# A change to a kernel

A Trainium2 kernel in raw Bass. Each change is traced through the code before it is run; then its result is given, and at the end why.

## The inputs

The reference program's inputs, by name, type and shape:

~~~text
L0_attn_x: float32 [1, 2048, 512]
L0_attn_W_DQ: float32 [128, 512]
L0_attn_W_UQ: float32 [2048, 128]
L0_attn_W_QR: float32 [1024, 128]
L0_attn_W_DKV: float32 [128, 512]
L0_attn_W_UK: float32 [2048, 128]
L0_attn_W_UV: float32 [2048, 128]
L0_attn_W_KR: float32 [64, 512]
L0_attn_W_O: float32 [512, 2048]
L0_ffn_weight: float32 [512, 512]
L0_ffn_lora_A: float32 [8, 16, 512]
L0_ffn_lora_B: float32 [8, 512, 16]
L0_ffn_router_w: float32 [8, 512]
~~~

## The kernel

This version passes the check below. Parts that the changes do not touch are left out, as marked.

~~~python
from contextlib import ExitStack
import concourse.bass as bass
from concourse import mybir
from concourse.alu_op_type import AluOpType as ALU
ACT = mybir.ActivationFunctionType
AX = mybir.AxisListType
F32 = mybir.dt.float32
F32R = mybir.dt.float32r
P = 128
SEQ = 2048
DIM = 512
KC = DIM // P
TILES = SEQ // P
HEADS = 16
LAT = 128
ROT = 64
HALF = ROT // 2
EXPERTS, RANK = 8, 16
ER = EXPERTS * RANK
# ... lines 20 to 25 left out
GROUP = 4
GROUPS = TILES // GROUP
GT = GROUP * P
# ... lines 29 to 34 left out
C_ALL = C_KR + 2 * ROT
SMALL = C_Q - C_A
COUPLES = TILES // 2
CT = 2 * P
UNITS = 2 * COUPLES
UHEADS = HEADS // 2
HQ = UHEADS * CT
HW = HQ // 2
# ... lines 43 to 45 left out
def since(eng, sem, count):
    if not isinstance(count, int) or count > 0:
        eng.wait_ge(sem, count)
def raw(ap):
    return ap.bitcast(F32)
class Persistent:
    def __init__(self, nc, ctx):
        def sb(name, shape, dt):
            return ctx.enter_context(nc.sbuf_tensor(name, shape, dt))
        self.cos = sb("cos", [P, SEQ + CT], F32)
        self.sin = sb("sin", [P, SEQ + CT], F32)
        self.absorb_h = sb("absorb_h", [P, HQ], F32R)
        self.absorb_l = sb("absorb_l", [P, HQ], F32R)
        self.qr_h = sb("qr_h", [P, 2 * GT], F32R)
        self.qr_l = sb("qr_l", [P, 2 * GT], F32R)
# ... lines 61 to 64 left out
class Top:
    def __init__(self, nc, ctx):
        with ExitStack() as lent:
            self.q_h, self.q_l, self.rot_hh, self.rot_l0 = (
                lent.enter_context(nc.sbuf_tensor(name, [P, HQ], F32R, side="right"))
                for name in ("q_h0", "q_l0", "rot_hh0", "rot_l0"))
            self.total = lent.enter_context(nc.sbuf_tensor("total0", [P, HQ], F32, side="right"))
        self.wo = ctx.enter_context(nc.sbuf_tensor("wo", [P, HEADS, DIM], F32, side="right"))
        self.uv = ctx.enter_context(nc.sbuf_tensor("uv", [P, HEADS, LAT], F32, side="right"))
def prepare(nc, keep, x, w_all, w_uq, w_uk, w_qr, lora_b, cos, sin, keys, values, linear, turned_out):
    ctx = ExitStack()
    with ctx:
        def sb(name, shape, dt=F32):
            return ctx.enter_context(nc.sbuf_tensor(name, shape, dt))
        def ps(name, shape):
            return ctx.enter_context(nc.psum_tensor(name, shape, F32))
        def sem(name):
            return ctx.enter_context(nc.semaphore(name))
        x_all = sb("x_all", [P, TILES, DIM])
        w_stage = sb("w_stage", [P, KC, C_ALL])
        w_h = sb("w_h", [P, KC, C_ALL], F32R)
        w_l = sb("w_l", [P, KC, C_ALL], F32R)
        xn = sb("xn", [P, GROUP, DIM])
        y = sb("y", [P, GROUP, DIM])
        qr_stage = sb("qr_stage", [P, 2 * GT])
        b_stage = sb("b_stage", [P, DIM])
        b_h = sb("b_h", [P, DIM], F32R)
        b_l = sb("b_l", [P, DIM], F32R)
        xt_h = sb("xt_h", [P, KC, GT], F32R)
        xt_l = sb("xt_l", [P, KC, GT], F32R)
# ... lines 95 to 99 left out
        weighted = sb("weighted", [P, GROUP, ER])
        rot_a = sb("rot_a", [P, GT])
        rot_b = sb("rot_b", [P, GT])
        ident = sb("ident", [P, P])
# ... lines 104 to 112 stand in the diff
        r1 = sb("r1", [P, GROUP])
        rt = [sb(f"rt{n}", [P, GROUP, EXPERTS]) for n in range(5)]
        rw = sb("rw", [P, GROUP, EXPERTS])
# ... lines 116 to 132 stand in the diff
        turn_used = sem("turn_used")
        worked = sem("worked")
        work_high = sem("work_high")
        work_used = sem("work_used")
        based = sem("based")
# ... lines 138 to 143 stand in the diff
        rope_s = sem("rope_s")
        r_scored = sem("r_scored")
        r_read = sem("r_read")
# ... lines 147 to 154 stand in the diff
        ROPE = 5
        KEY_STORES = 5
# ... lines 157 to 173 stand in the diff
                             raw(value_out[:, :, :])).then_inc(values_out, 16)
                sp.wait_ge(rope_s, ROPE * (g + 1))
                out = keys[bass.ds(g * GROUP, GROUP), :, :]
                sp.dma_start(out[:, :, 0:2 * P].rearrange("a p n -> p a n"),
                             raw(key_out[:, :, 0:2 * P])).then_inc(keys_out, 16)
                for n in range(4):
                    rows = out[:, (n // 2) * ROT:(n // 2 + 1) * ROT, 2 * P:SK].rearrange("a (f e) n -> e f a n", e=2)
                    sp.dma_start(rows[n % 2], raw(key_out[n * HALF:(n + 1) * HALF, :, 2 * P:SK])).then_inc(keys_out, 16)
                sp.wait_ge(y_done, GROUP * (g + 1))
                sp.dma_start(linear[bass.ds(g * GROUP, GROUP), :, :].rearrange("a p n -> p a n"),
                             y[:, :, :]).then_inc(y_out, 16)
            for n in range(2):
                sp.wait_ge(r_step, 4 * n + 4)
                sp.dma_start(turned_out[n].rearrange("w p n -> p w n"),
                             raw(rot_hl[n]).rearrange("p w e n -> p w (e n)")).then_inc(turned_stored, 16)
            sp.wait_ge(turned_stored, 32)
            sp.wait_ge(keys_out, 16 * KEY_STORES * GROUPS)
            for s in (values_out, y_out):
                sp.wait_ge(s, 16 * GROUPS)
        @block.gpsimd
        def _(pool):
            nc.gpsimd.memset(ident[:, :], 0.0).then_inc(cleared, 1)
            nc.gpsimd.memset(keep.causal[:, :], 1.0).then_inc(cleared, 1)
            nc.gpsimd.memset(keep.strip[:, :], 0.0).then_inc(cleared, 1)
            nc.gpsimd.memset(eps[:, :], EPS).then_inc(constants, 1)
            for e in range(EXPERTS):
                nc.gpsimd.memset(order[:, e:e + 1], float(EXPERTS - e)).then_inc(constants, 1)
            for t in (keep.cos, keep.sin, raw(keep.cq_h[:, :]), raw(keep.cq_l[:, :])):
                nc.gpsimd.memset(t[:, SEQ:SEQ + CT], 0.0).then_inc(constants, 1)
            pool.wait_ge(cleared, 3)
            nc.gpsimd.affine_select(out=ident[:, :], in_=ident[:, :], compare_op=ALU.not_equal, fill=1.0,
                                    base=0, pattern=[[-1, P]], channel_multiplier=1).then_inc(constants, 1)
            nc.gpsimd.affine_select(out=keep.causal[:, :], in_=keep.causal[:, :], compare_op=ALU.is_ge, fill=0.0,
                                    base=0, pattern=[[1, CT]], channel_multiplier=-1).then_inc(constants, 1)
            nc.gpsimd.memset(keep.strip[:, UHEADS - 1:UHEADS], 1.0).then_inc(constants, 1)
# ... lines 209 to 220 stand in the diff
                since(pe, turn_used, n + a - 1)
                for c in range(KC):
                    mm = pe.transpose(turn_ps[:, a % 2, c * P:(c + 1) * P], xn[:, a, c * P:(c + 1) * P], ident[:, :])
                mm.then_inc(turned, 1)
            for a in range(GROUP):
                turn_x(a, 0, 0)
            def rotary(n, banks):
                for m in range(4):
                    w, out = slice((4 * n + m) * P, (4 * n + m + 1) * P), banks[:, m // 2, (m % 2) * CT:(m % 2 + 1) * CT]
                    pe.matmul(out, keep.qr_h[:, w], keep.cq_h[:, 0:CT], start=True, stop=False)
# ... lines 231 to 237 stand in the diff
                    n = 0
                    for c in range(KC):
                        for xs, ws in ((xt_h, w_h), (xt_l, w_h), (xt_h, w_l)):
                            mm = pe.matmul(work_ps[:, a % 2, 0:SMALL], xs[:, c, a * P:(a + 1) * P],
                                           ws[:, c, C_A:C_Q], start=(n == 0), stop=(n == 3 * KC - 1))
                            n += 1
                    mm.then_inc(worked, 1)
                for k, col in enumerate((C_KV, C_Q, C_KR)):
                    pe.wait_ge(work_used, WORK * g + GROUP + k - 1)
                    n = 0
                    for c in range(KC):
                        for ws, xs in ((w_h, xt_h), (w_l, xt_h), (w_h, xt_l)):
                            mm = pe.matmul(work_ps[:, (GROUP + k) % 2, :], ws[:, c, col:col + P], xs[:, c, :],
# ... lines 251 to 261 stand in the diff
                    for c in range(KC):
                        for xs, ws in ((xt_h, w_h), (xt_l, w_h), (xt_h, w_l)):
                            mm = pe.matmul(base_ps[:, a, :], xs[:, c, a * P:(a + 1) * P], ws[:, c, 0:DIM],
                                           start=(n == 0), stop=False)
                            n += 1
                mm.then_inc(based, 1)
                if not last:
# ... lines 269 to 274 stand in the diff
                for a in range(GROUP):
                    pe.wait_ge(turn_used, n0 + a - 1)
                    pe.transpose(turn_ps[:, a % 2, 0:P], weighted[:, a, :], ident[:, :]).then_inc(turned, 1)
                for a in range(GROUP):
                    pe.wait_ge(turn_used, n0 + a + 1)
                    pe.matmul(base_ps[:, a, :], turn_h[:, a, :], b_h[:, :], start=False, stop=False)
# ... lines 281 to 313 stand in the diff
                    nc.scalar.copy(value_out[:, a, 0:P], work_ps[:, a % 2, C_KV - C_A:SMALL]).then_inc(work_high, 1)
                act.wait_ge(router_x, g + 1)
                nc.scalar.activation(rt[1][:, :, :], rt[0][:, :, :], ACT.Exp).then_inc(router_e, 1)
                since(act, keys_out, 16 * KEY_STORES * g)
                act.wait_ge(worked, WORK * g + GROUP + 1)
                nc.scalar.copy(key_out[:, :, 0:P],
# ... lines 320 to 325 stand in the diff
                        turn_x(a, TURN * g + GROUP)
                n0 = TURN * g + (GROUP if last else 2 * GROUP)
                for a in range(GROUP):
                    act.wait_ge(turned, n0 + a + 1)
                    nc.scalar.copy(turn_h[:, a, :], turn_ps[:, a % 2, 0:P]).then_inc(turn_high, 1)
                since(act, y_out, 16 * g)
# ... lines 332 to 364 stand in the diff
                                        moments[:, bass.ds(t, 1), 0], rstd[:, bass.ds(t, 1)],
                                        ALU.subtract, ALU.mult).then_inc(norm_done, 1)
            def turn_x(a, n):
                dve.wait_ge(turn_high, n + a + 1)
# ... lines 369 to 380 stand in the diff
                    nc.vector.tensor_tensor(value_out[:, a, P:SV], work_ps[:, a % 2, C_KV - C_A:SMALL],
                                            value_out[:, a, 0:P], ALU.subtract).then_inc(work_used, 1)
                shape = [P, GROUP, EXPERTS]
                logits = small[:, :, ER:ER + EXPERTS]
                ranks = order[:, :].unsqueeze(1).to_broadcast(shape)
                most = r1[:, :].unsqueeze(2).to_broadcast(shape)
                key, expo, first, second, rest = rt[0], rt[1], rt[2], rt[3], rt[4]
                step = [0]
                def then(ins):
                    step[0] += 1
                    ins.then_inc(router_s, 1)
                    dve.wait_ge(router_s, ROUTER * g + step[0])
                dve.wait_ge(work_used, WORK * g + GROUP)
                then(nc.vector.tensor_reduce(r1[:, :], logits, AX.X, ALU.max))
                nc.vector.tensor_tensor(rt[0][:, :, :], logits, most, ALU.subtract).then_inc(router_x, 1)
                then(nc.vector.tensor_tensor(first[:, :, :], logits, most, ALU.is_equal))
                then(nc.vector.tensor_tensor(second[:, :, :], first[:, :, :], ranks, ALU.mult))
                then(nc.vector.tensor_reduce(r1[:, :], second[:, :, :], AX.X, ALU.max))
                then(nc.vector.tensor_tensor(first[:, :, :], second[:, :, :], most, ALU.is_equal))
                then(nc.vector.scalar_tensor_tensor(out=rest[:, :, :], in0=first[:, :, :], scalar=-3.0e38, in1=logits,
                                                    op0=ALU.mult, op1=ALU.add))
                then(nc.vector.tensor_reduce(r1[:, :], rest[:, :, :], AX.X, ALU.max))
                then(nc.vector.tensor_tensor(second[:, :, :], rest[:, :, :], most, ALU.is_equal))
                then(nc.vector.tensor_tensor(rest[:, :, :], second[:, :, :], ranks, ALU.mult))
                then(nc.vector.tensor_reduce(r1[:, :], rest[:, :, :], AX.X, ALU.max))
                then(nc.vector.tensor_tensor(second[:, :, :], rest[:, :, :], most, ALU.is_equal))
                then(nc.vector.tensor_tensor(rest[:, :, :], first[:, :, :], second[:, :, :], ALU.add))
                dve.wait_ge(router_e, g + 1)
                then(nc.vector.tensor_tensor(rest[:, :, :], rest[:, :, :], expo[:, :, :], ALU.mult))
# ... lines 410 to 417 stand in the diff
                    rw[:, :, :].rearrange("p a e -> p (a e)").unsqueeze(2).to_broadcast([P, GROUP * EXPERTS, RANK]),
                    ALU.mult).then_inc(weighted_done, 1)
                assert step[0] == ROUTER
                dve.wait_ge(work_high, (WORK - 1) * g + GROUP + 1)
                nc.vector.tensor_tensor(key_out[:, :, P:2 * P], work_ps[:, 0, :].rearrange("p (a t) -> p a t", a=GROUP),
                                        key_out[:, :, 0:P], ALU.subtract).then_inc(work_used, 1)
# ... lines 424 to 429 stand in the diff
                nc.vector.tensor_tensor(rot_b[0:ROT, :], work_ps[ROT:P, 0, :], keep.sin[ROT:P, bass.ds(g * GT, GT)],
                                        ALU.mult).then_inc(work_used, 1)
                dve.wait_ge(work_used, WORK * (g + 1))
                nc.vector.tensor_tensor(rot_a[0:HALF, :], rot_a[0:HALF, :], rot_b[0:HALF, :],
                                        ALU.subtract).then_inc(rope_s, 1)
                nc.vector.tensor_tensor(rot_a[HALF:ROT, :], rot_a[HALF:ROT, :], rot_b[HALF:ROT, :],
                                        ALU.add).then_inc(rope_s, 1)
                dve.wait_ge(rope_s, ROPE * g + 3)
                turned_keys = rot_a[0:ROT, :].rearrange("p (a t) -> p a t", a=GROUP)
                nc.vector.tensor_copy(key_out[0:ROT, :, 2 * P:SK], turned_keys).then_inc(rope_s, 1)
# ... lines 440 to 452 stand in the diff
                    nc.vector.tensor_tensor(turn_l[:, a, :], turn_ps[:, a % 2, 0:P], turn_h[:, a, :],
                                            ALU.subtract).then_inc(turn_used, 1)
            def turn_queries(n, banks):
                dve.wait_ge(r_scored, n + 1)
                cos, sin = (w[:, 0:CT].unsqueeze(1).to_broadcast([P, 2, CT]) for w in (keep.cos, keep.sin))
                even, odd = (banks[:, eo, :].rearrange("p (g t) -> p g t", g=2) for eo in range(2))
                for out, rows, angle in zip(prod, (even, odd, even, odd), (cos, sin, sin, cos)):
                    nc.vector.tensor_tensor(out.rearrange("p (g t) -> p g t", g=2), rows, angle, ALU.mult).then_inc(r_read, 1)
                dve.wait_ge(r_read, 4 * n + 4)
                nc.vector.tensor_tensor(rot_f[:, 0, :], prod[0], prod[1], ALU.subtract).then_inc(r_step, 1)
                nc.vector.tensor_tensor(rot_f[:, 1, :], prod[2], prod[3], ALU.add).then_inc(r_step, 1)
                dve.wait_ge(r_step, 4 * n + 2)
                nc.vector.tensor_copy(rot_hl[n][:, 0, :, :], rot_f[:, :, :]).then_inc(r_step, 1)
# ... lines 466 to 476 stand in the diff
        self.couple, self.par = couple, par
        self.added = added
        self.n = 2 * couple + par
        last = isinstance(couple, int) and couple == COUPLES - 1
        self.has_next = not (last and par == 1)
        self.has_second = not last
# ... lines 483 to 509 left out
    before = PAIRS - 4 * COUPLES
# ... lines 511 to 513 left out
def attend(nc, keep, top, keys, values, turned, w_uv, w_o, heads_out, sums_out):
    ctx = ExitStack()
    with ctx:
        def sb(name, shape, dt=F32):
            return ctx.enter_context(nc.sbuf_tensor(name, shape, dt))
        def sem(name):
            return ctx.enter_context(nc.semaphore(name))
# ... lines 521 to 525 left out
        rot_l0 = [top.rot_l0, sb("rot_l01", [P, HQ], F32R)]
# ... lines 527 to 537 left out
        zeroed = sem("zeroed")
# ... lines 539 to 543 left out
        high_done = sem("high_done")
# ... lines 545 to 563 left out
        def one_of(ap, n):
            return ap[bass.ds(n, 1), :, :].rearrange("a p n -> (a p) n")
        def gather(eng, n, par, signal):
            mine = turned[bass.ds(n, 1), :, :, :]
            for to, rows, part in ((rot_hh, 0, 0), (rot_hh, ROT, 0), (rot_l0, 0, 1)):
                eng.dma_start(raw(to[par][rows:rows + ROT, :]).rearrange("r (q n) -> r q n", q=4),
                               mine[:, part, :, :].rearrange("a (q f) (e n) -> (f e) (a q) n", q=4, e=2)).then_inc(signal, 16)
        @block.sync
        def _(sp):
            loads_before = sp.alloc_register("loads_before")
            def pair(t, unit, k, slot, kind, prev):
# ... lines 575 to 578 left out
                since(sp, scored, 2 * (t - 1))
                since(sp, keys_in, loaded)
                sp.dma_start(raw(key_slot[slot][:, :]), one_of(keys, k)).then_inc(keys_in, 16)
                since(sp, weighed, 2 * (t - 1))
                since(sp, values_in, loaded)
                sp.dma_start(raw(value_slot[slot][:, :]), one_of(values, k)).then_inc(values_in, 16)
            sweep(sp, pair)
            sp.wait_ge(heads_stored, 16 * UNITS)
            sp.wait_ge(sums_stored, 16 * UNITS)
# ... lines 588 to 593 stand in the diff
                pool.wait_ge(sums_read, n + 1)
                pool.dma_start(one_of(sums_out, n), sums[:, :]).then_inc(sums_stored, 16)
            queries = pool.alloc_register("queries")
            pool.reg_mov(queries, 3)
            def during(n, par, first=False, has_next=True, has_second=True):
                if has_next:
                    since(pool, passed, 16 * n)
# ... lines 601 to 603 left out
                if not first:
                    store(n - 1)
                if has_second:
                    pool.wait_ge(r_step, 4 * n + 4)
                    pool.dma_start(turned[bass.ds(n + 2, 1), :, :, :].rearrange("a w p n -> p (a w) n"),
                                   raw(rot_hl[:, :, :, :]).rearrange("p w e n -> p w (e n)")).then_inc(passed, 16)
            during(0, 0, first=True)
# ... lines 611 to 619 left out
            pool.dma_start(top.uv[:, :, :], w_uv.rearrange("p (h l) -> p h l", h=HEADS)).then_inc(weights_in, 16)
            store(UNITS - 1)
        @block.tensor
        def _(pe):
            def latent(couple, heads, half):
                tokens = bass.ds(couple * CT, CT)
                for h in range(HH):
                    head = heads * UHEADS + half * HH + h
                    w, out = slice(head * P, (head + 1) * P), score_ps[:, half, h * CT:(h + 1) * CT]
                    pe.matmul(out, keep.absorb_h[:, w], keep.cq_h[:, tokens], start=True, stop=False)
                    pe.matmul(out, keep.absorb_h[:, w], keep.cq_l[:, tokens], start=False, stop=False)
                    mm = pe.matmul(out, keep.absorb_l[:, w], keep.cq_h[:, tokens], start=False, stop=True)
                mm.then_inc(q_scored, 1)
            def rotary(couple, heads):
                tokens = bass.ds(couple * CT, CT)
                for n in range(4):
# ... lines 636 to 639 left out
                    mm = pe.matmul(out, keep.qr_l[:, w], keep.cq_h[:, tokens], start=False, stop=True)
                mm.then_inc(r_scored, 1)
            def sum_up(par, out):
                for h in range(UHEADS):
                    mm = pe.matmul(out, keep.strip[:, UHEADS - 1 - h:2 * UHEADS - 1 - h],
                                   total[par][:, h * CT:(h + 1) * CT], start=(h == 0), stop=(h == UHEADS - 1))
                mm.then_inc(summed_up, 1)
            def scores(half, par, slot, kind):
# ... lines 648 to 653 left out
                for c in range(1 if kind == LATE else 2):
# ... lines 655 to 659 left out
                    mm = pe.matmul(out, key_rot, columns(rot_l0[par], c), start=False, stop=True)
                mm.then_inc(scored, 1)
            def weigh(t, half, slot, kind, last):
                pe.wait_ge(split, 2 * t + half + 1)
                high, low = value_slot[slot][:, 0:P], value_slot[slot][:, P:SV]
                first = kind == CORNER
                for c in range(2):
                    out = out_ps[:, 2 * half + c, :]
                    cols = slice(c * 512, (c + 1) * 512)
                    p_h, p_l = prob_h[half][:, cols], prob_l[half][:, cols]
                    if kind == LATE:
                        out = out.rearrange("p (h t) -> p h t", t=CT)[:, :, P:CT]
                        cols = slice(c * 256, (c + 1) * 256)
# ... lines 673 to 675 left out
                    mm = pe.matmul(out, low, p_h, start=False, stop=last)
                mm.then_inc(weighed, 1)
# ... lines 678 to 719 left out
            pe.wait_ge(zeroed, 2)
# ... lines 721 to 728 left out
        def _(act):
            def latent_high(unit, par, half):
                act.wait_ge(q_scored, 2 * unit + half + 1)
                nc.scalar.copy(q_h[par][:, half * HW:(half + 1) * HW], score_ps[:, half, :]).then_inc(q_high, 1)
# ... lines 733 to 737 left out
            def read_sums(n, bank):
                act.wait_ge(summed_up, n + 1)
                since(act, sums_stored, 16 * n)
                nc.scalar.copy(sums[:, :], bank[0:UHEADS, 0:CT]).then_inc(sums_read, 1)
            def pair(t, unit, k, slot, kind, prev):
# ... lines 743 to 751 left out
                def high(half):
                    act.wait_ge(clipped, 2 * t + half + 1)
                    since(act, weighed, 2 * t + half - 1)
                    nc.scalar.copy(prob_h[half][:, 0:width], prob[half][:, 0:width]).then_inc(high_done, 1)
                def begin(half):
                    since(act, summed_up, n - 1)
                    act.wait_ge(clipped, 2 * t + half + 1)
                    nc.scalar.copy(total[par][:, half * HW:(half + 1) * HW], prob[half][:, :]).then_inc(begun, 1)
# ... lines 760 to 790 left out
        def _(dve):
            def latent_low(unit, par, half):
                dve.wait_ge(q_high, 2 * unit + half + 1)
                cols = slice(half * HW, (half + 1) * HW)
                nc.vector.tensor_tensor(q_l[par][:, cols], score_ps[:, half, :], q_h[par][:, cols],
                                        ALU.subtract).then_inc(q_split, 1)
            def turn(n, couple):
# ... lines 798 to 801 left out
                for out, rows, angle in zip(prod, (even, odd, even, odd), (cos, sin, sin, cos)):
                    nc.vector.tensor_tensor(out[:, :].rearrange("p (g t) -> p g t", g=2), rows, angle,
                                            ALU.mult).then_inc(r_read, 1)
            def turned_split(n):
                dve.wait_ge(r_read, 4 * n + 4)
                nc.vector.tensor_tensor(rot_f[:, 0, :], prod[0][:, :], prod[1][:, :], ALU.subtract).then_inc(r_step, 1)
                nc.vector.tensor_tensor(rot_f[:, 1, :], prod[2][:, :], prod[3][:, :], ALU.add).then_inc(r_step, 1)
                since(dve, passed, 16 * n)
# ... lines 810 to 812 left out
                nc.vector.tensor_tensor(rot_hl[:, 1, :, :], rot_f[:, :, :], rot_hl[:, 0, :, :],
                                        ALU.subtract).then_inc(r_step, 1)
            def pair(t, unit, k, slot, kind, prev):
                n, par = unit.n, unit.par
                tokens = P if kind == LATE else CT
                for half in range(2):
# ... lines 819 to 823 left out
                    else:
# ... lines 825 to 827 left out
                        nc.vector.tensor_tensor(masked, masked, keep.causal[:, 0:P].unsqueeze(1).to_broadcast([P, HH, P]),
                                                ALU.mult).then_inc(clipped, 1)
                    if kind != CORNER:
                        sums = total[par][:, half * HW:(half + 1) * HW].rearrange("p (h t) -> p h t", t=CT)[:, :, CT - tokens:CT]
# ... lines 832 to 835 left out
                        nc.vector.tensor_tensor(sums, sums, p.rearrange("p (h t) -> p h t", t=tokens),
                                                ALU.add).then_inc(summed, 1)
                    dve.wait_ge(high_done, s + 1)
                    nc.vector.tensor_tensor(p_l, p, p_h, ALU.subtract).then_inc(split, 1)
                if kind == CORNER:
                    if unit.has_next:
                        latent_low(n + 1, 1 - par, 0)
                        latent_low(n + 1, 1 - par, 1)
                    if unit.has_second:
# ... lines 845 to 852 stand in the diff
def combine(nc, top, x, heads_in, sums_in, inverses, linear, out):
    ctx = ExitStack()
    with ctx:
        def sb(name, shape, dt=F32):
            return ctx.enter_context(nc.sbuf_tensor(name, shape, dt))
        def sem(name):
            return ctx.enter_context(nc.semaphore(name))
        FIRST = HEADS * 3 // 4
        all_sums = sb("all_sums", [UNITS * UHEADS, CT])
        merged_h = sb("merged_h", [P, HEADS, DIM], F32R)
        merged_l = sb("merged_l", [P, HEADS, DIM], F32R)
        rows = [sb(f"rows{n}", [P, HEADS, P]) for n in range(2)]
        scale = [sb(f"scale{n}", [P, HEADS, P]) for n in range(2)]
        rows_h = [sb(f"rows_h{n}", [P, HEADS, P], F32R) for n in range(2)]
        rows_l = [sb(f"rows_l{n}", [P, HEADS, P], F32R) for n in range(2)]
        x_in = [sb(f"x_in{n}", [P, DIM]) for n in range(2)]
# ... lines 869 to 872 left out
        sum_ps = ctx.enter_context(nc.psum_tensor("sum_ps", [P, 2, DIM], F32))
# ... lines 874 to 897 left out
        def _(sp):
# ... lines 899 to 912 left out
            def load_rest(t, par):
                since(sp, finished, t - 1)
                sp.dma_start(x_in[par][:, :], tile_of(x_tiles, t)).then_inc(gate_in[par], 16)
# ... lines 916 to 923 left out
            sp.dma_start(inverses.rearrange("u h t -> (u h) t"), all_sums[:, :]).then_inc(inverses_stored, 16)
# ... lines 925 to 938 left out
        def _(pe):
# ... lines 940 to 942 left out
            pe.wait_ge(merge_split, HEADS)
            def couple(n):
                for par in range(2):
                    t = 2 * n + par
                    since(pe, times[par], n)
                    for half in range(2):
                        pe.wait_ge(rows_split, 2 * t + half + 1)
                        for h in range(half * UHEADS, (half + 1) * UHEADS):
                            pe.matmul(sum_ps[:, par, :], rows_h[par][:, h, :], merged_h[:, h, :], start=(h == 0), stop=False)
                            pe.matmul(sum_ps[:, par, :], rows_h[par][:, h, :], merged_l[:, h, :], start=False, stop=False)
                            mm = pe.matmul(sum_ps[:, par, :], rows_l[par][:, h, :], merged_h[:, h, :],
                                           start=False, stop=(h == HEADS - 1))
                    mm.then_inc(projected[par], 1)
# ... lines 956 to 959 left out
        def _(act):
            def high_rows(t, par, n):
                since(act, projected[par], n)
                for half in range(2):
                    heads = slice(half * UHEADS, (half + 1) * UHEADS)
                    act.wait_ge(scaled, 2 * t + half + 1)
                    nc.scalar.copy(rows_h[par][:, heads, :], rows[par][:, heads, :]).then_inc(rows_high, 1)
# ... lines 967 to 970 left out
            for h in range(HEADS):
# ... lines 972 to 974 left out
                nc.scalar.copy(merged_h[:, h, :], merge_ps[:, h % 4, :]).then_inc(merge_high, 1)
# ... lines 976 to 983 left out
        def _(dve):
            dve.wait_ge(sums_loaded, 16)
            nc.vector.reciprocal(all_sums[:, :], all_sums[:, :]).then_inc(inverted, 1)
            def scale_rows(t, par, n):
                dve.wait_ge(rows_in[par], 32 * (n + 1))
                dve.wait_ge(scale_in[par], 32 * (n + 1))
                for half in range(2):
                    heads = slice(half * UHEADS, (half + 1) * UHEADS)
                    nc.vector.tensor_tensor(rows[par][:, heads, :], rows[par][:, heads, :], scale[par][:, heads, :],
                                            ALU.mult).then_inc(scaled, 1)
# ... lines 994 to 1029 left out
def program(nc, x, w_all, w_uq, w_uk, w_qr, lora_b, w_uv, w_o, cos, sin, out):
# ... lines 1031 to 1035 left out
    inverses = nc.dram_tensor("inverses", [UNITS, UHEADS, CT], F32, kind="Internal").ap()
    turned = nc.dram_tensor("turned", [UNITS, 2, P, 1024], F32, kind="Internal").ap()
    with ExitStack() as ctx:
        with ExitStack() as first_phases:
            keep = Persistent(nc, first_phases)
# ... lines 1041 to 1044 left out
def layout(L0_attn_x, L0_attn_W_DQ, L0_attn_W_UQ, L0_attn_W_QR, L0_attn_W_DKV, L0_attn_W_UK, L0_attn_W_UV,
# ... lines 1046 to 1049 left out
    w_all = np.concatenate([L0_ffn_weight, L0_ffn_lora_A.reshape(ER, DIM), L0_ffn_router_w, L0_attn_W_DKV,
# ... lines 1051 to 1053 left out
    w_qr = L0_attn_W_QR.reshape(2, 4, 2, HALF, 2, LAT).transpose(5, 0, 4, 2, 1, 3).reshape(LAT, 2 * GT)
# ... lines 1055 to 1074 left out
~~~

## The check

Each version is built for the chip and then run in the instruction-level simulator with its race detector on. The run must end, and the outputs must be finite and agree with the reference within bounds. A version can fail by a data race, a semaphore race, a deadlock, NaN or inf, wrong values, a read of memory that it has not written, or a refusal by the build. The simulator fills memory that was never written with NaN and refuses most reads of bytes that still belong to an earlier tile.

## Change 1, to the kernel above

~~~diff
--- before.py
+++ after.py
@@ -104,9 +104,9 @@
         prod = [w_stage[:, 0, n * 512:(n + 1) * 512] for n in range(2)] + [w_stage[:, 1, n * 512:(n + 1) * 512] for n in range(2)]
         rot_f = w_stage[:, 2, 0:1024].rearrange("p (e n) -> p e n", e=2)
         rot_hl = [x_all[:, 4 * n:4 * n + 4, :].bitcast(F32R).rearrange("p (w e) n -> p w e n", w=2) for n in range(2)]
-        stats = sb("stats", [P, TILES, 6])
+        stats = sb("stats", [P, GROUP, 6])
         moments = sb("moments", [P, TILES, 2])
-        deviation = sb("deviation", [P, TILES])
+        deviation = sb("deviation", [P, GROUP])
         rstd = sb("rstd", [P, TILES])
         eps = sb("eps", [P, 1])
         order = sb("order", [P, EXPERTS])
@@ -116,17 +116,18 @@
         base_ps = ps("base_ps", [P, GROUP, DIM])
         turn_ps = ps("turn_ps", [P, 2, 512])
         work_ps = ps("work_ps", [P, 2, 512])
-        x_in = [sem(f"x_in{g}") for g in range(GROUPS)]
-        uqk_in, w_in, rest_in = sem("uqk_in"), sem("w_in"), sem("rest_in")
+        x_in, x_late = [sem(f"x_in{g}") for g in range(2)], sem("x_late")
+        w_in = [sem(f"w_in{c}") for c in range(KC)]
+        uqk_in, rest_in, qr_in = sem("uqk_in"), sem("rest_in"), sem("qr_in")
         constants = sem("constants")
         cleared = sem("cleared")
         absorbed = sem("absorbed")
         absorb_high = sem("absorb_high")
         absorb_split = sem("absorb_split")
-        high_done = sem("high_done")
-        low_done = sem("low_done")
-        chain = sem("chain")
-        var_done, dev_done = sem("var_done"), sem("dev_done")
+        w_high, w_low = sem("w_high"), sem("w_low")
+        rest_high, rest_low = sem("rest_high"), sem("rest_low")
+        stats_done, var_done = sem("stats_done"), sem("var_done")
+        dev_done, rstd_done = sem("dev_done"), sem("rstd_done")
         norm_done = sem("norm_done")
         turned = sem("turned")
         turn_high = sem("turn_high")
@@ -138,6 +139,7 @@
         router_x = sem("router_x")
         router_e = sem("router_e")
         router_s = sem("router_s")
+        shares_done = sem("shares_done")
         weighted_done = sem("weighted_done")
         linear_done = sem("linear_done")
         y_done = sem("y_done")
@@ -147,8 +149,8 @@
         r_step = sem("r_step")
         turned_stored = sem("turned_stored")
         keys_out, values_out, y_out = sem("keys_out"), sem("values_out"), sem("y_out")
-        uq = xn[:, :, :].rearrange("p a n -> p (a n)")
-        uk = y[:, :, :].rearrange("p a n -> p (a n)")
+        uq = x_all[:, 2 * GROUP:3 * GROUP, :].rearrange("p a n -> p (a n)")
+        uk = x_all[:, 3 * GROUP:4 * GROUP, :].rearrange("p a n -> p (a n)")
         WORK = GROUP + 3
         TURN = 2 * GROUP
         ROUTER = 15
@@ -157,17 +159,23 @@
         block = ctx.enter_context(nc.Block())
         @block.sync
         def _(sp):
+            def load_x(g, signal):
+                sp.dma_start(x_all[:, g * GROUP:(g + 1) * GROUP, :],
+                             x[g * GT:(g + 1) * GT, :].rearrange("(a p) n -> p a n", p=P)).then_inc(signal, 16)
+            load_x(0, x_in[0])
+            for c in range(KC):
+                sp.dma_start(w_stage[:, c, :], w_all[c * P:(c + 1) * P, :]).then_inc(w_in[c], 16)
             sp.dma_start(uq, w_uq).then_inc(uqk_in, 16)
             sp.dma_start(uk, w_uk).then_inc(uqk_in, 16)
-            for g in range(GROUPS):
-                sp.dma_start(x_all[:, g * GROUP:(g + 1) * GROUP, :],
-                             x[g * GT:(g + 1) * GT, :].rearrange("(a p) n -> p a n", p=P)).then_inc(x_in[g], 16)
-                if g == 0:
-                    sp.dma_start(w_stage[:, :, :], w_all.rearrange("(c p) n -> p c n", p=P)).then_inc(w_in, 16)
-            sp.dma_start(qr_stage[:, :], w_qr).then_inc(rest_in, 16)
+            load_x(1, x_in[1])
             sp.dma_start(b_stage[:, :], lora_b).then_inc(rest_in, 16)
             sp.dma_start(keep.cos[:, 0:SEQ], cos).then_inc(rest_in, 16)
             sp.dma_start(keep.sin[:, 0:SEQ], sin).then_inc(rest_in, 16)
+            sp.dma_start(qr_stage[:, :], w_qr).then_inc(qr_in, 16)
+            sp.wait_ge(absorbed, 2)
+            load_x(2, x_late)
+            sp.wait_ge(x_late, 16)
+            load_x(3, x_late)
             with sp.Fori(0, GROUPS) as g:
                 sp.wait_ge(work_used, WORK * g + GROUP)
                 sp.dma_start(values[bass.ds(g * GROUP, GROUP), :, :].rearrange("a p n -> p a n"),
@@ -209,12 +217,13 @@
         CONSTANTS = 1 + EXPERTS + 4 + 3
         @block.tensor
         def _(pe):
-            pe.wait_ge(uqk_in, 32)
-            for h in range(HEADS):
-                mm = pe.matmul(base_ps[:, h // 4, (h % 4) * P:(h % 4 + 1) * P], uq[:, h * P:(h + 1) * P],
-                               uk[:, h * P:(h + 1) * P], start=True, stop=True)
-                if h % 8 == 7:
-                    mm.then_inc(absorbed, 1)
+            def absorb():
+                pe.wait_ge(uqk_in, 32)
+                for h in range(HEADS):
+                    mm = pe.matmul(base_ps[:, h // 4, (h % 4) * P:(h % 4 + 1) * P], uq[:, h * P:(h + 1) * P],
+                                   uk[:, h * P:(h + 1) * P], start=True, stop=True)
+                    if h % 8 == 7:
+                        mm.then_inc(absorbed, 1)
             pe.wait_ge(constants, CONSTANTS)
             def turn_x(a, ready, n):
                 pe.wait_ge(norm_done, ready + a + 1)
@@ -231,7 +240,7 @@
                     pe.matmul(out, keep.qr_h[:, w], keep.cq_l[:, 0:CT], start=False, stop=False)
                     mm = pe.matmul(out, keep.qr_l[:, w], keep.cq_h[:, 0:CT], start=False, stop=True)
                 mm.then_inc(r_scored, 1)
-            def group(g, last):
+            def group(g, first=False, last=False):
                 pe.wait_ge(turn_used, TURN * g + GROUP)
                 for a in range(GROUP):
                     since(pe, work_used, WORK * g + (a - 1 if a else 0))
@@ -251,11 +260,15 @@
                                            start=(n == 0), stop=(n == 3 * KC - 1))
                             n += 1
                     mm.then_inc(worked, 1)
+                if first:
+                    absorb()
+                    pe.wait_ge(absorb_split, 2)
                 if last:
+                    pe.wait_ge(rest_low, 2)
                     rotary(0, turn_ps)
                 since(pe, y_done, GROUP * g)
                 for a in range(GROUP):
-                    if last and a == 2:
+                    if last and a == 1:
                         pe.wait_ge(work_used, WORK * GROUPS)
                         rotary(1, work_ps)
                     n = 0
@@ -269,6 +282,8 @@
                     for a in range(GROUP):
                         turn_x(a, GROUP * (g + 1), TURN * g + GROUP)
                 pe.wait_ge(weighted_done, g + 1)
+                if first:
+                    pe.wait_ge(rest_low, 1)
                 if last:
                     pe.wait_ge(r_read, 4)
                 n0 = TURN * g + (GROUP if last else 2 * GROUP)
@@ -281,33 +296,29 @@
                     pe.matmul(base_ps[:, a, :], turn_l[:, a, :], b_h[:, :], start=False, stop=False)
                     pe.matmul(base_ps[:, a, :], turn_h[:, a, :], b_l[:, :], start=False,
                               stop=True).then_inc(linear_done, 1)
-            pe.wait_ge(absorb_split, 2)
-            pe.wait_ge(low_done, 3)
-            group(0, False)
+            pe.wait_ge(w_low, KC)
+            group(0, first=True)
             with pe.Fori(1, GROUPS - 1) as g:
-                group(g, False)
-            group(GROUPS - 1, True)
+                group(g)
+            group(GROUPS - 1, last=True)
         @block.scalar
         def _(act):
-            for half in range(2):
-                act.wait_ge(absorbed, half + 1)
-                nc.scalar.copy(keep.absorb_h[:, half * HW:(half + 1) * HW],
-                               base_ps[:, 2 * half:2 * half + 2, :]).then_inc(absorb_high, 1)
-            act.wait_ge(w_in, 16)
-            nc.scalar.copy(w_h[:, :, :], w_stage[:, :, :]).then_inc(high_done, 1)
-            act.wait_ge(rest_in, 64)
-            nc.scalar.copy(keep.qr_h[:, :], qr_stage[:, :]).then_inc(high_done, 1)
-            nc.scalar.copy(b_h[:, :], b_stage[:, :]).then_inc(high_done, 1)
-            act.wait_ge(var_done, 1)
-            act.wait_ge(constants, 1)
-            nc.scalar.activation(deviation[:, :], moments[:, :, 1], ACT.Sqrt, bias=eps[:, 0:1]).then_inc(dev_done, 1)
+            def deviations(g):
+                act.wait_ge(var_done, g + 1)
+                since(act, rstd_done, g)
+                nc.scalar.activation(deviation[:, :], moments[:, bass.ds(g * GROUP, GROUP), 1], ACT.Sqrt,
+                                     bias=eps[:, 0:1]).then_inc(dev_done, 1)
+            act.wait_ge(constants, CONSTANTS)
+            deviations(0)
             def turn_x(a, n):
                 act.wait_ge(turned, n + a + 1)
                 nc.scalar.copy(xt_h[:, :, a * P:(a + 1) * P],
                                turn_ps[:, a % 2, :].rearrange("p (c t) -> p c t", c=KC)).then_inc(turn_high, 1)
             for a in range(GROUP):
                 turn_x(a, 0)
-            def group(g, last):
+                act.wait_ge(w_in[a], 16)
+                nc.scalar.copy(w_h[:, a, :], w_stage[:, a, :]).then_inc(w_high, 1)
+            def group(g, first=False, last=False):
                 since(act, values_out, 16 * g)
                 for a in range(GROUP):
                     act.wait_ge(worked, WORK * g + a + 1)
@@ -320,6 +331,17 @@
                                work_ps[:, 0, :].rearrange("p (a t) -> p a t", a=GROUP)).then_inc(work_high, 1)
                 act.wait_ge(worked, WORK * g + GROUP + 2)
                 nc.scalar.copy(keep.cq_h[:, bass.ds(g * GT, GT)], work_ps[:, 1, :]).then_inc(work_high, 1)
+                if first:
+                    for half in range(2):
+                        act.wait_ge(absorbed, half + 1)
+                        nc.scalar.copy(keep.absorb_h[:, half * HW:(half + 1) * HW],
+                                       base_ps[:, 2 * half:2 * half + 2, :]).then_inc(absorb_high, 1)
+                    act.wait_ge(rest_in, 48)
+                    nc.scalar.copy(b_h[:, :], b_stage[:, :]).then_inc(rest_high, 1)
+                    act.wait_ge(qr_in, 16)
+                    nc.scalar.copy(keep.qr_h[:, :], qr_stage[:, :]).then_inc(rest_high, 1)
+                if not last:
+                    deviations(g + 1)
                 if not last:
                     act.wait_ge(based, g + 1)
                     for a in range(GROUP):
@@ -332,33 +354,24 @@
                 for a in range(GROUP):
                     act.wait_ge(linear_done, GROUP * g + a + 1)
                     nc.scalar.copy(y[:, a, :], base_ps[:, a, :]).then_inc(y_done, 1)
-            group(0, False)
+            group(0, first=True)
             with act.Fori(1, GROUPS - 1) as g:
-                group(g, False)
-            group(GROUPS - 1, True)
+                group(g)
+            group(GROUPS - 1, last=True)
         @block.vector
         def _(dve):
-            for half in range(2):
-                dve.wait_ge(absorb_high, half + 1)
-                cols = slice(half * HW, (half + 1) * HW)
-                nc.vector.tensor_tensor(keep.absorb_l[:, cols], base_ps[:, 2 * half:2 * half + 2, :].rearrange("p b n -> p (b n)"),
-                                        keep.absorb_h[:, cols], ALU.subtract).then_inc(absorb_split, 1)
-            for t in range(TILES):
-                if t % GROUP == 0:
-                    dve.wait_ge(x_in[t // GROUP], 16)
-                nc.vector.bn_stats(stats[:, t, :], x_all[:, t, :]).then_inc(chain, 1)
-            for t in range(TILES):
-                dve.wait_ge(chain, t + 1)
-                ins = nc.vector.bn_aggr(moments[:, t, :], stats[:, t, :])
-            ins.then_inc(var_done, 1)
-            dve.wait_ge(high_done, 1)
-            nc.vector.tensor_tensor(w_l[:, :, :], w_stage[:, :, :], w_h[:, :, :], ALU.subtract).then_inc(low_done, 1)
-            dve.wait_ge(high_done, 3)
-            nc.vector.tensor_tensor(keep.qr_l[:, :], qr_stage[:, :], keep.qr_h[:, :], ALU.subtract).then_inc(low_done, 1)
-            nc.vector.tensor_tensor(b_l[:, :], b_stage[:, :], b_h[:, :], ALU.subtract).then_inc(low_done, 1)
-            dve.wait_ge(dev_done, 1)
-            nc.vector.reciprocal(rstd[:, :], deviation[:, :]).then_inc(chain, 1)
-            dve.wait_ge(chain, TILES + 1)
+            def statistics(g):
+                for a in range(GROUP):
+                    t = bass.ds(g * GROUP + a, 1)
+                    nc.vector.bn_stats(stats[:, a, :], x_all[:, t, :].rearrange("p a n -> p (a n)")).then_inc(stats_done, 1)
+                for a in range(GROUP):
+                    dve.wait_ge(stats_done, GROUP * g + a + 1)
+                    ins = nc.vector.bn_aggr(moments[:, bass.ds(g * GROUP + a, 1), :].rearrange("p a n -> p (a n)"), stats[:, a, :])
+                ins.then_inc(var_done, 1)
+            def inverses(g):
+                dve.wait_ge(dev_done, g + 1)
+                nc.vector.reciprocal(rstd[:, bass.ds(g * GROUP, GROUP)], deviation[:, :]).then_inc(rstd_done, 1)
+                dve.wait_ge(rstd_done, g + 1)
             def normalise(g, a):
                 t = g * GROUP + a
                 nc.vector.tensor_scalar(xn[:, a, :], x_all[:, bass.ds(t, 1), :].rearrange("p a n -> p (a n)"),
@@ -369,12 +382,17 @@
                 cols = slice(a * P, (a + 1) * P)
                 nc.vector.tensor_tensor(xt_l[:, :, cols], turn_ps[:, a % 2, :].rearrange("p (c t) -> p c t", c=KC),
                                         xt_h[:, :, cols], ALU.subtract).then_inc(turn_used, 1)
+            dve.wait_ge(x_in[0], 16)
+            statistics(0)
+            inverses(0)
             for a in range(GROUP):
                 normalise(0, a)
             for a in range(GROUP):
                 turn_x(a, 0)
+                dve.wait_ge(w_high, a + 1)
+                nc.vector.tensor_tensor(w_l[:, a, :], w_stage[:, a, :], w_h[:, a, :], ALU.subtract).then_inc(w_low, 1)
             dve.wait_ge(constants, CONSTANTS)
-            def group(g, last):
+            def group(g, first=False, last=False):
                 for a in range(GROUP):
                     dve.wait_ge(work_high, (WORK - 1) * g + a + 1)
                     nc.vector.tensor_copy(small[:, a, :], work_ps[:, a % 2, 0:ER + EXPERTS])
@@ -410,8 +428,8 @@
                 then(nc.vector.tensor_reduce(r1[:, :], rest[:, :, :], AX.X, ALU.add))
                 then(nc.vector.reciprocal(r1[:, :], r1[:, :]))
                 nc.vector.scalar_tensor_tensor(out=rw[:, :, :], in0=rest[:, :, :], scalar=LORA_SCALE, in1=most,
-                                               op0=ALU.mult, op1=ALU.mult).then_inc(chain, 1)
-                dve.wait_ge(chain, g + TILES + 2)
+                                               op0=ALU.mult, op1=ALU.mult).then_inc(shares_done, 1)
+                dve.wait_ge(shares_done, g + 1)
                 nc.vector.tensor_tensor(
                     weighted[:, :, :].rearrange("p a (e r) -> p (a e) r", r=RANK),
                     small[:, :, 0:ER].rearrange("p a (e r) -> p a e r", r=RANK),
@@ -424,6 +442,8 @@
                 dve.wait_ge(work_high, (WORK - 1) * g + GROUP + 2)
                 nc.vector.tensor_tensor(keep.cq_l[:, bass.ds(g * GT, GT)], work_ps[:, 1, :],
                                         keep.cq_h[:, bass.ds(g * GT, GT)], ALU.subtract).then_inc(work_used, 1)
+                if first:
+                    dve.wait_ge(rest_in, 48)
                 dve.wait_ge(worked, WORK * g + WORK)
                 nc.vector.tensor_tensor(rot_a[0:ROT, :], work_ps[0:ROT, 0, :], keep.cos[0:ROT, bass.ds(g * GT, GT)],
                                         ALU.mult).then_inc(rope_s, 1)
@@ -440,13 +460,29 @@
                 dve.wait_ge(rope_s, ROPE * g + 4)
                 nc.vector.tensor_tensor(key_out[ROT:P, :, 2 * P:SK], turned_keys, key_out[0:ROT, :, 2 * P:SK],
                                         ALU.subtract).then_inc(rope_s, 1)
+                if first:
+                    for half in range(2):
+                        dve.wait_ge(absorb_high, half + 1)
+                        cols = slice(half * HW, (half + 1) * HW)
+                        nc.vector.tensor_tensor(keep.absorb_l[:, cols], base_ps[:, 2 * half:2 * half + 2, :].rearrange("p b n -> p (b n)"),
+                                                keep.absorb_h[:, cols], ALU.subtract).then_inc(absorb_split, 1)
+                    dve.wait_ge(rest_high, 1)
+                    nc.vector.tensor_tensor(b_l[:, :], b_stage[:, :], b_h[:, :], ALU.subtract).then_inc(rest_low, 1)
+                    dve.wait_ge(rest_high, 2)
+                    nc.vector.tensor_tensor(keep.qr_l[:, :], qr_stage[:, :], keep.qr_h[:, :], ALU.subtract).then_inc(rest_low, 1)
+                    dve.wait_ge(x_in[1], 16)
                 if not last:
+                    if not first:
+                        dve.wait_ge(x_late, 16 * g)
+                    statistics(g + 1)
+                    inverses(g + 1)
                     for a in range(GROUP):
                         normalise(g + 1, a)
                     for a in range(GROUP):
                         turn_x(a, TURN * g + GROUP)
                 if last:
                     turn_queries(0, turn_ps)
+                    turn_queries(1, work_ps)
                 n0 = TURN * g + (GROUP if last else 2 * GROUP)
                 for a in range(GROUP):
                     dve.wait_ge(turn_high, n0 + a + 1)
@@ -466,11 +502,10 @@
                 dve.wait_ge(r_step, 4 * n + 3)
                 nc.vector.tensor_tensor(rot_hl[n][:, 1, :, :], rot_f[:, :, :], rot_hl[n][:, 0, :, :],
                                         ALU.subtract).then_inc(r_step, 1)
-            group(0, False)
+            group(0, first=True)
             with dve.Fori(1, GROUPS - 1) as g:
-                group(g, False)
-            group(GROUPS - 1, True)
-            turn_queries(1, work_ps)
+                group(g)
+            group(GROUPS - 1, last=True)
 FULL, CORNER, LATE = range(3)
 class Unit:
     def __init__(self, couple, par, added):
@@ -588,6 +623,8 @@
             sp.wait_ge(weights_in, 32)
         @block.gpsimd
         def _(pool):
+            for n in range(2):
+                nc.gpsimd.memset(raw(rot_l0[n][ROT:P, :]), 0.0).then_inc(zeroed, 1)
             def store(n):
                 pool.wait_ge(out_read, 2 * n + 2)
                 pool.dma_start(one_of(heads_out, n), head_rows[:, :]).then_inc(heads_stored, 16)
@@ -845,8 +882,6 @@
                         turn(n, unit.couple + 1)
                 if kind == LATE and unit.has_second:
                     turned_split(n)
-            for n in range(2):
-                nc.vector.memset(raw(rot_l0[n][ROT:P, :]), 0.0).then_inc(zeroed, 1)
             latent_low(0, 0, 0)
             latent_low(0, 0, 1)
             sweep(dve, pair)
~~~

### Trace

1. Hunks in order.
 - Buffers: `stats` becomes `[P, GROUP, 6]` and `deviation` becomes `[P, GROUP]`.
 - Semaphores: `x_in` shrinks to two and `x_late` is added; `w_in` is one per chunk; `qr_in` is split off `rest_in`; `w_high/w_low`, `rest_high/rest_low`, `stats_done`, `rstd_done` and `shares_done` replace `high_done`, `low_done` and `chain`.
 - `uq` and `uk` move from `xn`/`y` to `x_all` groups 2 and 3.
 - SP: the load order changes; groups 2 and 3 load after `absorbed`.
 - PE: `absorb()` moves inside group 0; `rotary(1, ...)` moves to `a == 1`; new `rest_low` waits.
 - ACT: per-group `deviations`, per-chunk `w_h`, and the absorb, `b_h` and `qr_h` copies in group 0.
 - DVE: per-group `statistics`/`inverses`, per-chunk `w_l`, a `rest_in` wait added, `turn_queries(1, work_ps)` inside the last group.
 - attend: the memsets of `rot_l0[n][ROT:P]` move from vector to gpsimd.

2. New names. `uq` holds GROUP*DIM = 2048 columns, equal to HEADS*P. `x_in[0]`, `x_in[1]` and `x_late` cover four groups. No printed line of `prepare` still uses `high_done`, `low_done` or `chain`; the attend `high_done` is its own. Semaphores grow from 12 to 19 in this set, small beside the 256 on the core, of which some are reserved. SBUF shrinks.

3. Can `load_x(2)` overwrite `uq` while PE reads it? SP holds at `sp.wait_ge(absorbed, 2)`. The increments sit on h = 7 and h = 15, and the Trainium skill's TensorE page states that matmuls start and end in program order, so 2 means all 16 are done. The reads themselves wait for `uqk_in` 32, the full count of two DMAs. Loads 0 and 1 touch other tiles.

4. Could `x_late` be met by mixed increments? SP waits for 16 before issuing `load_x(3)`. DVE in the loop waits `16 * g`: g=1 needs 16 and reads group 2; g=2 needs 32 and reads group 3. Group 0 uses `x_in[1]` for group 1. Never two in flight on that semaphore. `rest_in` is waited only at 48, all three DMAs, and each `w_in[c]` has one DMA.

5. Does group 0 deadlock? PE finishes four `worked` products and three columns, needing `work_used` up to GROUP+1 from DVE, then `absorb()`. ACT passes its work copies and reaches `absorbed`; DVE passes the router, key, cq and rope, where `rest_in` 48 was issued by SP before its own wait. ACT copies both halves, DVE subtracts both, `absorb_split` reaches 2, PE goes on. SP's store loop comes after `load_x(3)`, but group 0 needs none of its stores: `since(act, values_out, 0)` and `since(act, keys_out, 0)` emit nothing. Group 1 then needs `values_out` 16, which the loop supplies. No cycle appears.

6. `base_ps` banks during absorb: ACT half 0 reads banks 0-1 while PE may write 2-3; ACT half 1 reads 2-3 while DVE reads 0-1. PE writes base tile 0 only after `absorb_split` 2, which follows both ACT copies through `absorb_high`. No pair meets in one bank.

7. Statistics. Group 0: `bn_stats` gives `stats_done` 1..4 and each `bn_aggr` waits a+1; the last raises `var_done` to 1. ACT waits for `constants` 16 (1+8+4+3), so `eps` is written, then writes `deviation`, `dev_done` 1. DVE inverts and waits `rstd_done` 1 before `normalise`. Group 1 overwrites `deviation`: ACT holds `since(act, rstd_done, 1)`. For g+1=3: `stats_done` 13..16, `var_done` 4, `dev_done` 4, `rstd_done` 3 on ACT. Is reuse of `stats` racing with the old `bn_aggr`? `dev_done` of the previous group follows its `var_done`, and DVE waited for it. The moments read by `normalise` pass through the same chain; earlier `bn_aggr` instructions carry no increment, but VectorE's queue is strict FIFO and the last one's completion follows theirs.

8. Does `deviations(g + 1)` block ACT against DVE? ACT has issued all `work_high`, Exp and, in group 0, `absorb_high` and `rest_high` before it. DVE needs those, PE's `worked` and the loads to reach `statistics(g + 1)`. PE's `worked` needs neither. ACT then resumes for `based`.

9. Weights. PE waits `w_low` KC = 4 before group 0. ACT chunk a copies after `turn_x(a)` and `w_in[a]`; DVE subtracts after `w_high` a+1. PE's transposes need `norm_done` and `turn_used`, ahead of each subtraction. `prod` and `rot_f` later overwrite `w_stage` on DVE, after all ACT reads through `w_high` 4.

10. `b_l` and `b_h`: PE waits `rest_low` 1 before the LoRA matmuls in group 0, and the first increment belongs to `b_l`. `qr_h`/`qr_l`: last group waits 2 before `rotary(0, turn_ps)`. cos and sin: the `rest_in` 48 wait stands before the first read, `rot_a`.

11. Last group, g=3. `rotary(1, work_ps)` at a=1 waits `work_used` 28, raised by `rot_b` (7 per group), so all readers of `work_ps` are done. It does not wait on `turn_queries(0)`. DVE runs `turn_queries(0)` then waits `r_scored` 2, which PE reaches without DVE. PE then needs `weighted_done` 4, already given, and `r_read` 4 before transposing into `turn_ps`. No cycle.

12. Back-to-back turn queries reuse `prod` and `rot_f`. `prod` is rewritten after `r_step` 2 was waited, which covers both readers. `rot_f` is rewritten after `r_read` 8; does that cover the `rot_hl[0][:, 1]` subtraction? That subtraction precedes the four products in the FIFO VectorE queue, so their completed increments imply it is done. `rot_hl[1]` is other tiles of `x_all`. SP waits `r_step` 4 and 8, all DVE increments.

13. Pool memsets: SBUF only, rows 64..127, fp32 view. Gathers write rows 0..63 of `rot_l0`, so no overlap in Pool or DMA. `pe.wait_ge(zeroed, 2)` remains and still receives two increments. Lines between that wait and the first scores are left out, but the wait is unchanged.

14. Dynamic operands: `moments[:, bass.ds(g * GROUP, GROUP), 1]` on ACT is [P, GROUP], the shape of `deviation`, and `x_all[:, t, :]` flattened to [P, 512] on DVE has the shape of an existing access; `bn_aggr` writes [P, 2] from [P, 6].

15. No fault was followed to an end. The riskiest new access is the load of x over `uq`/`uk`, closed by `sp.wait_ge(absorbed, 2)`; next is the `rot_f` reuse, closed by `dve.wait_ge(r_read, 4 * n + 4)`. The forecast is that the version passes.

Verdict before the run: it passes the check (chance of passing: 87 in 100).

### Result

The version failed with a data race.

~~~text
PsumBankConflict: PSUM bank conflict (core 0): DVE READ(base_ps) and the earlier PE WRITE(base_ps) both use PSUM bank 0, partitions 0-31, and nothing orders them: the earlier instruction is PE instruction #292 and engine DVE is only synchronized with PE instructions through #280.
Prior Instruction I-516 :  PE Matmult out=[dt.float32@base_ps_set:[[2048, 128], [1, 512]]] in=[dt.float32r@w_l_set+3096:[[4128, 128], [1, 512]], dt.float32r@xt_h_set+1536:[[2048, 128], [1, 128]]] start_tensor_calc=False stop_tensor_calc=False tile_size=(128, 128) tile_position=(0, 0) 
Current Instruction I-1342 : DVE TensorTensor wait:S[absorb_high]>=1 out=[dt.float32r@absorb_l_set:[[2048, 128], [1, 1024]]] in=[dt.float32@base_ps_set:[[2048, 128], [1, 1024]], dt.float32r@absorb_h_set:[[2048, 128], [1, 1024]]] op=AluOpType.subtract  update:S[absorb_split]++1
~~~

## Trying a fix

The message pairs DVE I-1342, the half-0 `absorb_l` subtraction, with PE #292 writing `base_ps` bank 0. PE through the end of group 0 counts 196 transposes and matmuls; group 1 adds 48 and 36, giving #280, then 12 for base tile 0, giving #292. So DVE runs the absorb block again in group 1, where its old `absorb_high` count already passes. The DVE `group` binds `key, expo, first, second, rest = rt[0], ...`, which overwrites the new parameter `first` with a tensor that counts as true. Every later `if first:` is taken, and `if not first:` drops the `x_late` wait, so group 2 and 3 statistics are unguarded too. The repair must keep the flag separate. Renaming the DVE parameter cures every use and leaves the router arithmetic untouched. The printed PE and ACT `group` bodies rebind nothing.

~~~diff
--- before.py
+++ after.py
@@ -393,5 +393,5 @@
                 nc.vector.tensor_tensor(w_l[:, a, :], w_stage[:, a, :], w_h[:, a, :], ALU.subtract).then_inc(w_low, 1)
             dve.wait_ge(constants, CONSTANTS)
-            def group(g, first=False, last=False):
+            def group(g, opening=False, last=False):
                 for a in range(GROUP):
                     dve.wait_ge(work_high, (WORK - 1) * g + a + 1)
@@ -443,5 +443,5 @@
                 nc.vector.tensor_tensor(keep.cq_l[:, bass.ds(g * GT, GT)], work_ps[:, 1, :],
                                         keep.cq_h[:, bass.ds(g * GT, GT)], ALU.subtract).then_inc(work_used, 1)
-                if first:
+                if opening:
                     dve.wait_ge(rest_in, 48)
                 dve.wait_ge(worked, WORK * g + WORK)
@@ -461,5 +461,5 @@
                 nc.vector.tensor_tensor(key_out[ROT:P, :, 2 * P:SK], turned_keys, key_out[0:ROT, :, 2 * P:SK],
                                         ALU.subtract).then_inc(rope_s, 1)
-                if first:
+                if opening:
                     for half in range(2):
                         dve.wait_ge(absorb_high, half + 1)
@@ -473,5 +473,5 @@
                     dve.wait_ge(x_in[1], 16)
                 if not last:
-                    if not first:
+                    if not opening:
                         dve.wait_ge(x_late, 16 * g)
                     statistics(g + 1)
@@ -503,5 +503,5 @@
                 nc.vector.tensor_tensor(rot_hl[n][:, 1, :, :], rot_f[:, :, :], rot_hl[n][:, 0, :, :],
                                         ALU.subtract).then_inc(r_step, 1)
-            group(0, first=True)
+            group(0, opening=True)
             with dve.Fori(1, GROUPS - 1) as g:
                 group(g)
~~~

DVE now subtracts the absorbed weights only in group 0, before PE passes `absorb_split` 2, and waits for `x_late` 16 and 32 in groups 1 and 2. `absorb_split` ends at 2 and `rest_low` at 2, as their waits expect. No buffer or semaphore is added. The remaining risk is a fault behind this one, in the late x loads, the back-to-back `turn_queries` or the Pool memsets; their orderings hold when recounted, so a pass is likely. Chance of passing: 90 in 100.

The patched version passed the check.

The run confirms that keeping DVE's flag apart from the router's tensor removes the message and lets the version pass; it was not run on a chip. This cures the fault. It adds no order beyond the `x_late` waits that the change itself wrote, and gives up no overlap or part of the change. The late loads and the Pool memsets passed as part of the whole, untested alone. No other printed place needs mending.

## Why change 1 failed

The deciding rule is Python's, seen in the code: an assignment inside a function rebinds a parameter of the same name, and a Python `if` is decided while the instructions are being emitted. The kernel before the change had the same router assignment, but its `def group(g, last)` had no such flag, and its absorb block stood ahead of the groups, so nothing misread the name.

A chip would go wrong too (not run): `keep.absorb_l` would be recomputed from the base sums, and the Trainium skill's PSUM page says such overlapping accesses raise `PSUM_COLLISION`.

The trace in hindsight. Step 6 went wrong: it took DVE's absorb block to be emitted for group 0 alone, so it examined no later writer of `base_ps`. No step visited the unpacking line, although it stands in the printed router between the new `def group(g, first=False, last=False)` and the new `if first:`.

Step 4 is false for the same reason: DVE emits no `x_late` wait, so the statistics of groups 2 and 3 rely on `x_in[1]`. Step 10 missed that `b_l` and `keep.qr_l` are rewritten in every group and that `rest_low` keeps rising. Step 15 falls with these.

Steps 7 and 12 also infer completion from VectorE's FIFO order. The message does not blame those lines, and the patched version keeps them. The semaphore count in step 2, 12 to 19, is right.

To carry over. When a change adds a flag parameter to an existing builder function, search the unchanged body for any assignment to that name before each new `if`, and list which unrolled copies and loop bodies really emit the guarded instructions and waits.
